# A change to a kernel

A Trainium2 kernel in raw Bass. Each change is traced through the code before it is run; then its result is given, and at the end why.

## The kernel

This version passes the check below. Parts that the changes do not touch are left out, as marked.

~~~python
from contextlib import ExitStack
import numpy as np
import concourse.bass as bass
from concourse import mybir
F32 = mybir.dt.float32
BF16 = mybir.dt.bfloat16
U16 = mybir.dt.uint16
U32 = mybir.dt.uint32
ALU = mybir.AluOpType
ACT = mybir.ActivationFunctionType
AX = mybir.AxisListType
P = 128
# ... lines 13 to 20 left out
N_EXP, TOP_K, CAP, INTER = 32, 6, 256, 176
SLOTS = N_EXP * CAP
# ... lines 23 to 30 left out
        self.sem, self.base, self.unit = sem, base, unit
    def at(self, n):
        return self.base + n * self.unit
class Signals:
# ... lines 35 to 40 left out
        sem = self.ctx.enter_context(self.nc.semaphore(name))
        self.ends[sem] = 0
        return sem
    def claim(self, name, n, unit=1, own=False):
        if own:
            sem = self.new(name)
        else:
            words = name.split("_")
            kind = words[1] if words[1] in ("d", "p", "v", "a", "g") else words[0]
            pool, at = self.shared.setdefault(kind, []), self.taken.get(kind, 0)
# ... lines 51 to 59 left out
        self.engine, self.sem, self.n = engine, sem, 0
    def mark(self, instruction):
        instruction.then_inc(self.sem, 1)
        self.n += 1
        return self.n
    def after(self, n=None):
# ... lines 66 to 70 left out
        self.bank = [ctx.enter_context(nc.psum_tensor(f"bank{i}", [P, BANK], F32)) for i in range(8)]
# ... lines 72 to 86 left out
        sem = lambda n: self.sig.claim(n, 0, own=True).sem
        self.dve = Chain(nc.vector, sem("dve_order"))
# ... lines 89 to 142 left out
def constants():
# ... lines 144 to 158 left out
    c["c_expert"] = np.tile(np.arange(N_EXP, dtype=np.float32), (P, 1))
    c["c_slot0"] = np.tile(np.arange(N_EXP, dtype=np.float32) * CAP - 1.0, (P, 1))
# ... lines 161 to 163 left out
class TernaryWeights:
    PIECE = 768
    def __init__(self, k, names, width, count, least):
        self.k, self.names, self.width, self.count, self.least = k, names, width, count, least
# ... lines 168 to 194 left out
    def means(self, v, ps):
        return v.tensor_scalar(self.m[:, :], ps[:, 0:3], 1.0 / self.count, self.least, ALU.mult, ALU.max)
# ... lines 197 to 216 left out
class Attention(Stage):
# ... lines 218 to 235 left out
    def starts(self, t, after):
        b, rest = divmod(t - after + self.LEAD, self.heads)
        return b if rest == 0 and 0 <= b < B else None
    def ended(self, t, after):
        b, rest = divmod(t - after + 1, self.heads)
        return b - 1 if rest == 0 and 0 < b <= B else None
    def eighth(self, t, after):
        g, rest = divmod(t - after + 1, 8)
        return g - 1 if rest == 0 and 0 < g <= self.NH // 8 else None
    def quad(self, t):
        q, rest = divmod(t - self.VALUES + 1, 4)
# ... lines 247 to 332 left out
    def loads(self, b):
        i, J = b % self.NST, self.J
        loads = []
        for w, stack in enumerate((self.stack_q, self.stack_k)):
            rows = self.cut[b, w].rearrange("(s j d) c n -> j (d c) s n", j=J, d=self.hd)
            for j in range(J):
                row = 64 * j + self.ROWS
                loads.append((stack[64 * j:row, i, :, :], rows[j]))
                if self.layer == 3:
                    loads.append((stack[row:row + self.MROWS, i, :, :],
                                  self.m_out[b, w].unsqueeze(1).to_broadcast([self.MROWS, self.NS, D])))
        return loads
    def rows(self, h, more=0):
        j = h % self.J
        return slice(64 * j, 64 * j + self.ROWS + self.MROWS + more), h % self.heads // self.J
# ... lines 348 to 390 left out
    def rows_of_ones(self, sp):
        sp.wait_ge(self.v_one.sem, self.v_one.at(1))
        for i in range(self.NST):
            for j in range(self.J):
                row = 64 * j + self.ROWS + self.MROWS
                sp.dma_start(self.stack_k[row:row + self.NX, i, :, :],
                             self.one16[:, :].unsqueeze(1).to_broadcast([self.NX, self.NS, D])).then_inc(self.d_one.sem, 16)
# ... lines 398 to 406 left out
    def store_cut(self, sp, b):
# ... lines 408 to 411 left out
        sp.dma_start(self.cut[b, 0, :, 0:3, :], q[:, 0:1, :].to_broadcast([P, 3, D])).then_inc(d.sem, 16)
        sp.dma_start(self.cut[b, 1, :, 0:3, :], kk[:, :, :]).then_inc(d.sem, 16)
        sp.dma_start(self.cut[b, 0, :, 3:5, :], q[:, 1:2, :].to_broadcast([P, 2, D])).then_inc(d.sem, 16)
# ... lines 415 to 439 left out
    def load_O(self, sp, b):
# ... lines 441 to 445 left out
        sp.dma_start(self.den[:, i, :], self.r_out[b].unsqueeze(1).to_broadcast([self.heads, self.hd, D])).then_inc(self.d_or[i].sem, 16)
# ... lines 447 to 490 left out
    def values(self, t, q):
        b, first = divmod(4 * q, self.heads)
# ... lines 493 to 599 left out
    def maximum(self, v, h):
        g, at = divmod(h, 8)
# ... lines 602 to 611 left out
        at = self.starts(t, 0)
# ... lines 613 to 622 left out
        at = self.starts(t, 4)
# ... lines 624 to 632 left out
        for w, what, after in ((1, "C", 7), (0, "X", 10)):
# ... lines 634 to 642 left out
        at = self.starts(t, 9)
# ... lines 644 to 650 left out
        at = self.ended(t, self.VALUES + 14)
# ... lines 652 to 661 left out
        at = self.ended(t, self.SUM)
# ... lines 663 to 671 left out
        at = self.ended(t, self.SUM + 3)
# ... lines 673 to 711 left out
    def store_maxima(self, a, g):
        b, first = divmod(8 * g, self.heads)
# ... lines 714 to 805 left out
class Combine:
    def __init__(self, k):
        self.k = k
    def allocate(self, ctx):
        self.slot = self.k.sb("slot", [P, B, TOP_K], U32, ctx)
        self.wts = self.k.sb("wts", [P, B, 8], F32, ctx)
    def signals(self):
        claim = self.k.sig.claim
        self.d_row = [claim(f"c_d_row{j}", B, 16, own=True) for j in range(TOP_K)]
        self.v_add = claim("c_v_add", B * TOP_K, own=True)
    def gather(self, g, rows, b, j):
        if b:
            g.wait_ge(self.v_add.sem, self.v_add.at(TOP_K * (b - 1) + j + 1))
        at = bass.IndirectOffsetOnAxis(ap=self.slot[:, b, j:j + 1], axis=0)
        g.indirect_dma_start(rows[:, j, :], None, self.k.obuf, at, bounds_check=SLOTS, oob_is_err=False).then_inc(self.d_row[j].sem, 16)
    def add(self, v, rows, b, j):
        X = self.k.X
        v.wait_ge(self.d_row[j].sem, self.d_row[j].at(b + 1))
        if j:
            v.wait_ge(self.v_add.sem, self.v_add.at(TOP_K * b + j))
        v.scalar_tensor_tensor(X[:, b, :], rows[:, j, :], self.wts[:, b, j:j + 1], X[:, b, :], ALU.mult, ALU.add).then_inc(self.v_add.sem, 1)
class Fp8Weights:
# ... lines 828 to 868 left out
    def centre_kv(self, v, c_):
# ... lines 870 to 874 left out
        c.mark(v.scalar_tensor_tensor(keys, self.wmean[:, c_, :].unsqueeze(2).to_broadcast([P, GROUPS1, HD1]), -1.0 / HD1, keys,
# ... lines 876 to 883 left out
        for at in (0, 4):
# ... lines 885 to 898 left out
    def centred(self, v, n):
# ... lines 900 to 910 left out
        v.scalar_tensor_tensor(rest, mean.unsqueeze(2).to_broadcast([P, heads, HD1]), -1.0 / HD1, x, ALU.mult,
# ... lines 912 to 927 left out
TILES = SLOTS // P
class MoeTop6(Stage):
    NG = 4
    GROUPS = B // NG
# ... lines 932 to 934 left out
    LEFT, HALF = INTER - P, P // 2
    W13 = 2 * P + HALF + INTER - P
    PLACES = (0, P), (HALF, HALF + INTER - P)
    def __init__(self, k, combine, fp8):
        self.k, self.combine, self.fp8 = k, combine, fp8
        self.ctx = ExitStack()
    def allocate(self):
        k, NG = self.k, self.NG
        s = lambda name, shape, dt=F32: k.sb(f"m_{name}", shape, dt, self.ctx)
        self.token = s("token", [P, TILES], U32)
        self.xe = s("xe", [P, self.R, 2, D])
        self.w13 = s("w13", [P, self.R, DC, self.W13])
        with ExitStack() as c:
            s = lambda name, shape, dt=F32: k.sb(f"m_{name}", shape, dt, c)
            self.xn, self.xnT = s("xn", [P, B, D]), s("xnT", [P, DC, B, P])
            self.gate = s("gate", [P, DC, N_EXP])
            self.tri, self.ones16, self.trif = s("tri", [P, P], BF16), s("ones16", [P, P], BF16), s("trif", [P, P])
            self.expert, self.slot0 = s("expert", [P, N_EXP]), s("slot0", [P, N_EXP])
            self.ex, self.total = s("ex", [P, NG, N_EXP]), s("total", [P, N_EXP])
# ... lines 954 to 960 stand in the diff
            self.keep, self.where = s("keep", [P, NG, N_EXP]), s("where", [P, NG, N_EXP])
            self.slotf = s("slotf", [P, B, TOP_K])
            self.stats, self.mv, self.rstd = s("stats", [P, B, 6]), s("mv", [P, B, 2]), s("rstd", [P, B])
            self.sw13, self.sw2 = s("sw13", [P, 2, DC, self.SI]), s("sw2", [P, 3, D])
            self.sg, self.hs = s("sg", [P, 2, BANK]), s("hs", [P, 2, 3, BANK])
        with ExitStack() as c:
            s = lambda name, shape, dt=F32: k.sb(f"m_{name}", shape, dt, c)
            self.fp8.allocate_staging(c)
            self.w2, self.xeT = s("w2", [P, self.R2, 2, D]), s("xeT", [P, 2, DC, CAP])
            self.he, self.sge, self.oe = s("he", [P, 2, 2, CAP]), s("sge", [P, 2, 2, CAP]), s("oe", [P, 2, 2, D])
        self.rows_in = k.xbuf.rearrange("(b p) d -> p b d", p=P)
        self.rows_out = k.obuf[0:SLOTS, :].rearrange("(e s p) d -> e p s d", e=N_EXP, p=P)
        self.signals()
    def signals(self):
        claim, G = self.k.sig.claim, self.GROUPS
        self.d_par = claim("d_par", 6, 16)
        self.d_sw = claim("d_weights", 3, 16)
        self.d_rows = claim("m_d_rows", G, 16)
        self.v_hot, self.p_who, self.v_who, self.v_token = claim("m_v_hot", G), claim("m_p_who", G + 1), claim("m_v_who", G), claim("m_v_token", 1)
        self.v_var, self.g_rstd, self.v_one = claim("v_var", 3), claim("g_rstd", 3), claim("m_v_one", 1)
        self.v_n, self.p_tr, self.a_T = claim("v_n", B), claim("p_tr", B // 2), claim("a_T", B // 2)
        self.p_lg, self.v_lg, self.a_ex, self.v_hit, self.p_cnt, self.v_cnt, self.v_slot = (
            claim(n, G) for n in ("p_lg", "v_lg", "m_a_ex", "m_v_hit", "m_p_cnt", "m_v_cnt", "m_v_slot"))
        self.p_ua, self.p_ub, self.a_sg, self.v_hs = (claim(n, 3 * G) for n in ("p_ua", "p_ub", "a_sg", "v_h"))
        self.p_dn, self.v_dn = claim("p_dn", 2 * G), claim("v_dn", 2 * G)
        E = N_EXP
# ... lines 987 to 995 left out
    def sp(self, sp):
# ... lines 997 to 1001 left out
        sp.dma_start(self.count[:, :], A["c_count"]).then_inc(self.d_par.sem, 16)
        sp.dma_start(self.lane[:, :], A["c_lane"]).then_inc(self.d_par.sem, 16)
# ... lines 1004 to 1006 left out
        for g in range(self.GROUPS):
# ... lines 1008 to 1013 left out
        sp.wait_ge(self.v_dn.sem, self.v_dn.at(2 * self.GROUPS))
# ... lines 1015 to 1017 left out
        self.fp8.load(sp, 1)
        for e in range(self.R, N_EXP):
            self.load_up(sp, e)
            self.load_down(sp, e)
            if e % 2 == 0 and 6 <= e <= 2 * len(self.fp8.cuts):
                self.fp8.load(sp, e // 2 - 1)
            if e == N_EXP - 8:
                self.fp8.load_kv(sp)
    def load_up(self, sp, e):
        r = e % self.R
        if e >= self.R:
            sp.wait_ge(self.p_eb.sem, self.p_eb.at(e - self.R + 1))
        sp.dma_start(self.w13[:, r, :, :], self.k.A["w13"][e]).then_inc(self.d_w13[r].sem, 16)
    def load_down(self, sp, e):
        A, r2 = self.k.A, e % self.R2
        if e >= self.R2:
            sp.wait_ge(self.p_ed.sem, self.p_ed.at(e - self.R2 + 1))
        sp.dma_start(self.w2[:, r2, 0, :], A["w2"][e, 0:P, :]).then_inc(self.d_w2[r2].sem, 16)
        sp.dma_start(self.w2[self.HALF:self.HALF + self.LEFT, r2, 1, :], A["w2"][e, P:INTER, :]).then_inc(self.d_w2[r2].sem, 16)
    def pe(self, t):
# ... lines 1038 to 1056 stand in the diff
            if e < N_EXP:
                self.expert_in(t, e)
            if 1 <= e <= N_EXP:
                self.expert_up(t, e - 1)
            if e >= 2:
                self.expert_down(t, e - 2)
    def transposes(self, t, g):
        for pair in range(2):
            n, b0, ps = 2 * g + pair, 4 * g + 2 * pair, self.k.bank[6 * pair]
            t.wait_ge(self.v_n.sem, self.v_n.at(b0 + 2))
            if n >= 2:
                t.wait_ge(self.a_T.sem, self.a_T.at(n - 1))
            for i in range(2):
                for c_ in range(DC):
# ... lines 1071 to 1077 stand in the diff
        for i in range(4):
            for c_ in range(DC):
                x = t.matmul(ps[:, i * N_EXP:(i + 1) * N_EXP], self.xnT[:, c_, 4 * g + i, :], self.gate[:, c_, :],
                             start=(c_ == 0), stop=(c_ == DC - 1))
        x.then_inc(self.p_lg.sem, 1)
    def counts(self, t, g):
        ps = self.at_bank_of_counts(g)
        t.wait_ge(self.v_hit.sem, self.v_hit.at(g + 1))
        if g == 0:
            t.wait_ge(self.v_one.sem, self.v_one.at(1))
        for i in range(self.NG):
            at = ps[:, i * N_EXP:(i + 1) * N_EXP]
            for m in range(i + 1):
                t.matmul(at, self.ones16[:, :], self.hit[:, g, m, :], start=(m == 0), stop=False)
# ... lines 1092 to 1101 stand in the diff
                         start=(i == 0), stop=(i == self.NG * TOP_K - 1))
        x.then_inc(self.p_who.sem, 1)
    def turn_tokens(self, t):
        t.wait_ge(self.v_who.sem, self.v_who.at(self.GROUPS))
        t.transpose(self.k.bank[0][:, 0:P], self.who[:, :], self.k.ident[:, :]).then_inc(self.p_who.sem, 1)
    def shared_up(self, t, g, n):
        u = 3 * g + n
        r, w = pieces(self.SI)[n]
# ... lines 1110 to 1115 stand in the diff
            x = t.matmul(pa[0:w, :], self.sw13[:, 0, c_, r:r + w], xg[:, c_, :], start=(c_ == 0), stop=(c_ == DC - 1))
        x.then_inc(self.p_ua.sem, 1)
        if u == 1:
            t.wait_ge(self.v_cnt.sem, self.v_cnt.at(1))
        if u >= 2:
            t.wait_ge(self.v_hs.sem, self.v_hs.at(u - 1))
        for c_ in range(DC):
            x = t.matmul(pb[0:w, :], self.sw13[:, 1, c_, r:r + w], xg[:, c_, :], start=(c_ == 0), stop=(c_ == DC - 1))
        x.then_inc(self.p_ub.sem, 1)
    def shared_down(self, t, g, pair):
        ps = self.k.bank[6 + pair]
        t.wait_ge(self.v_hs.sem, self.v_hs.at(3 * g + 3))
        if g:
            t.wait_ge(self.v_dn.sem, self.v_dn.at(2 * (g - 1) + pair + 1))
        for tt in range(2):
            for n, (r, w) in enumerate(pieces(self.SI)):
                x = t.matmul(ps[:, tt * D:(tt + 1) * D], self.hs[0:w, g % 2, n, (2 * pair + tt) * P:(2 * pair + tt + 1) * P],
                             self.sw2[0:w, n, :], start=(n == 0), stop=(n == 2))
        x.then_inc(self.p_dn.sem, 1)
    def expert_in(self, t, e):
# ... lines 1136 to 1138 left out
        if e < 2:
            t.wait_ge(self.v_dn.sem, self.v_dn.at(2 * self.GROUPS))
# ... lines 1141 to 1153 left out
        for ps, at, w, done in ((pa[:, 0:CAP], 0, P, None), (pa[0:self.W13 - 2 * P, CAP:2 * CAP], 2 * P, self.W13 - 2 * P, self.p_ea),
                                (pb[:, 0:CAP], P, P, self.p_eb)):
# ... lines 1156 to 1158 left out
                x.then_inc(done.sem, 1)
    def expert_down(self, t, e):
        i, r2 = e % 2, e % self.R2
        ps = self.k.bank[4 + i]
        t.wait_ge(self.v_he.sem, self.v_he.at(2 * e + 2))
        t.wait_ge(self.d_w2[r2].sem, self.d_w2[r2].at(2 * (e // self.R2 + 1)))
        if e >= 2:
            t.wait_ge(self.v_oe.sem, self.v_oe.at(e - 1))
        for s_ in range(2):
            for n, (lo, hi) in enumerate(self.PLACES):
                x = t.matmul(ps[:, s_ * D:(s_ + 1) * D], self.he[lo:hi, i, n, s_ * P:(s_ + 1) * P], self.w2[lo:hi, r2, n, :],
                             start=(n == 0), stop=(n == 1))
        x.then_inc(self.p_ed.sem, 1)
    def dve(self, v):
        k, c, X, G = self.k, self.k.dve, self.k.X, self.GROUPS
        for n in range(3):
            self.moments(v, n)
            if n:
                self.normalise(v, n - 1)
# ... lines 1178 to 1196 stand in the diff
                self.shared_add(v, g - 1, 1)
# ... lines 1198 to 1206 stand in the diff
        for e in range(N_EXP + 2):
            if 1 <= e <= N_EXP:
                self.expert_product(v, e - 1)
            if e >= 2:
                self.expert_copy(v, e - 2)
            n, odd = divmod(e - 2, 2)
            if not odd and 0 <= n - 2 < len(self.fp8.cuts):
                self.fp8.left(v, n - 2)
            if odd and 0 <= n - 3 < len(self.fp8.cuts):
                self.fp8.third(v, n - 3)
            if odd and 0 <= n < len(self.fp8.cuts):
                self.fp8.centred(v, n)
            if e in (N_EXP - 2, N_EXP):
                self.fp8.centre_kv(v, (e - N_EXP + 2) // 2)
    def moments(self, v, n):
        c = self.k.dve
        bs = self.PARTS[n]
        for b in bs:
            c.mark(v.bn_stats(self.stats[:, b, :], self.k.X[:, b, :]))
        c.after()
        for b in bs:
            c.mark(v.bn_aggr(self.mv[:, b, :], self.stats[:, b, :]))
        c.after()
        at = slice(bs[0], bs[-1] + 1)
        v.tensor_scalar(self.rstd[:, at], self.mv[:, at, 1], EPS, None, ALU.add).then_inc(self.v_var.sem, 1)
    def normalise(self, v, n):
        v.wait_ge(self.g_rstd.sem, self.g_rstd.at(n + 1))
        for b in self.PARTS[n]:
            v.tensor_scalar(self.xn[:, b, :], self.k.X[:, b, :], self.mv[:, b, 0:1], self.rstd[:, b:b + 1],
                            ALU.subtract, ALU.mult).then_inc(self.v_n.sem, 1)
    def spread(self, a, n):
        return a.unsqueeze(len(a.shape)).to_broadcast(list(a.shape) + [n])
    def weights(self, v, g):
        c, NG = self.k.dve, self.NG
# ... lines 1241 to 1247 stand in the diff
    def choose(self, v, g):
        c, NG = self.k.dve, self.NG
        bs, sl = range(NG * g, NG * (g + 1)), slice(NG * g, NG * (g + 1))
        wts, ntop, hot, e, hit = self.combine.wts, self.ntop, self.hot, self.ex[:, :, :], self.hit
        v.wait_ge(self.a_ex.sem, self.a_ex.at(g + 1))
        c.mark(v.tensor_reduce(ntop[:, sl, 1], e, AX.X, ALU.add))
        c.after()
        c.mark(v.reciprocal(ntop[:, sl, 1], ntop[:, sl, 1]))
        c.mark(v.scalar_tensor_tensor(e, e, FLT_MIN, e, ALU.is_ge, ALU.mult))
        c.after()
        c.mark(v.tensor_tensor(e, e, self.spread(ntop[:, sl, 1], N_EXP), ALU.mult))
        c.after()
        c.mark(v.scalar_tensor_tensor(e, e, FLT_MIN, e, ALU.is_ge, ALU.mult))
        c.after()
        for i, b in enumerate(bs):
            c.mark(v.max(wts[:, b, :], self.ex[:, i, :]))
        c.after()
        for i, b in enumerate(bs):
            c.mark(v.max_index(self.topi[:, b, :], wts[:, b, :], self.ex[:, i, :]))
        c.after()
        c.mark(v.tensor_copy(self.topf[:, sl, :], self.topi[:, sl, :]))
        c.after()
        every = self.expert[:, :].unsqueeze(1).unsqueeze(1).to_broadcast([P, NG, TOP_K, N_EXP])
        c.mark(v.tensor_tensor(hot[:, :, :, :], every, self.spread(self.topf[:, sl, 0:TOP_K], N_EXP), ALU.is_equal))
        c.after()
        v.tensor_reduce(hit[:, g, 1:1 + NG, :], hot[:, :, :, :].rearrange("p i k e -> p i e k"), AX.X, ALU.max).then_inc(self.v_hit.sem, 1)
        v.wait_ge(self.v_hit.sem, self.v_hit.at(g + 1))
        c.mark(v.tensor_reduce(self.total[:, :], hit[:, g, :, :].rearrange("p i e -> p e i"), AX.X, ALU.add))
        c.after()
        c.mark(v.tensor_copy(hit[:, g + 1, 0, :], self.total[:, :]))
    def slots(self, v, g):
        c, NG = self.k.dve, self.NG
        sl = slice(NG * g, NG * (g + 1))
        slot, hot = self.combine.slot, self.hot
        counts = self.at_bank_of_counts(g).rearrange("p (b e) -> p b e", b=NG)
        v.wait_ge(self.p_cnt.sem, self.p_cnt.at(g + 1))
        c.mark(v.tensor_scalar(self.keep[:, :, :], counts, float(CAP), None, ALU.is_le))
        v.scalar_tensor_tensor(self.where[:, :, :], counts, -float(SLOTS), self.slot0[:, :].unsqueeze(1).to_broadcast([P, NG, N_EXP]),
                               ALU.add, ALU.add).then_inc(self.v_cnt.sem, 1)
        v.wait_ge(self.v_cnt.sem, self.v_cnt.at(g + 1))
        c.mark(v.tensor_tensor(self.where[:, :, :], self.where[:, :, :], self.keep[:, :, :], ALU.mult))
        c.after()
        c.mark(v.tensor_tensor(hot[:, :, :, :], hot[:, :, :, :], self.where[:, :, :].unsqueeze(2).to_broadcast([P, NG, TOP_K, N_EXP]),
                               ALU.mult))
        c.after()
        c.mark(v.tensor_reduce(self.slotf[:, sl, :], hot[:, :, :, :], AX.X, ALU.add))
        c.after()
        v.tensor_scalar(slot[:, sl, :], self.slotf[:, sl, :], float(SLOTS), None, ALU.add).then_inc(self.v_slot.sem, 1)
    def places(self, v, g):
        c, NG = self.k.dve, self.NG
        sl = slice(NG * g, NG * (g + 1))
        slot, tile = self.combine.slot[:, sl, :], self.in_tile
        if g:
            v.wait_ge(self.p_who.sem, self.p_who.at(g))
        else:
            v.wait_ge(self.v_slot.sem, self.v_slot.at(1))
        c.mark(v.tensor_scalar(self.cut[:, 0, :, :], slot, 7, None, ALU.logical_shift_right))
        c.mark(v.tensor_scalar(self.cut[:, 1, :, :], slot, P - 1, None, ALU.bitwise_and))
# ... lines 1306 to 1319 stand in the diff
        v.wait_ge(self.p_who.sem, self.p_who.at(g + 1))
        if g:
            v.wait_ge(self.v_who.sem, self.v_who.at(g))
            v.tensor_tensor(self.who[:, :], self.who[:, :], ps, ALU.add).then_inc(self.v_who.sem, 1)
        else:
            v.tensor_copy(self.who[:, :], ps).then_inc(self.v_who.sem, 1)
    def end_tokens(self, v):
        ps, c = self.k.bank[0], self.k.dve
        v.wait_ge(self.p_who.sem, self.p_who.at(self.GROUPS + 1))
        c.mark(v.tensor_copy(self.who[:, :], ps[:, 0:P]))
        c.after()
        v.scalar_tensor_tensor(self.token[:, :], self.who[:, TILES:2 * TILES], float(P), self.who[:, 0:TILES], ALU.mult,
                               ALU.add).then_inc(self.v_token.sem, 1)
    def shared_product(self, v, g, n):
        u, w = 3 * g + n, pieces(self.SI)[n][1]
        v.wait_ge(self.a_sg.sem, self.a_sg.at(u + 1))
        v.wait_ge(self.p_ub.sem, self.p_ub.at(u + 1))
        if g >= 2:
            v.wait_ge(self.p_dn.sem, self.p_dn.at(2 * (g - 1)))
        v.tensor_tensor(self.hs[0:w, g % 2, n, :], self.sg[0:w, u % 2, :], self.k.bank[3 + 2 * (u % 2)][0:w, :],
                        ALU.mult).then_inc(self.v_hs.sem, 1)
# ... lines 1341 to 1344 left out
                        ALU.add).then_inc(self.v_dn.sem, 1)
    def expert_product(self, v, e):
        i = e % 2
        v.wait_ge(self.p_eb.sem, self.p_eb.at(e + 1))
        if e >= 2:
            v.wait_ge(self.p_ed.sem, self.p_ed.at(e - 1))
        for n, (lo, hi) in enumerate(self.PLACES):
            v.wait_ge(self.a_se.sem, self.a_se.at(2 * e + n + 1))
            v.tensor_tensor(self.he[lo:hi, i, n, :], self.sge[lo:hi, i, n, :],
                            (self.k.bank[2 * i + 1][:, 0:CAP], self.k.bank[2 * i][lo:hi, CAP:2 * CAP])[n],
                            ALU.mult).then_inc(self.v_he.sem, 1)
    def expert_copy(self, v, e):
        i = e % 2
        v.wait_ge(self.p_ed.sem, self.p_ed.at(e + 1))
        if e >= 2:
            v.wait_ge(self.d_oe[i].sem, self.d_oe[i].at(e // 2))
        v.tensor_copy(self.oe[:, i, :, :].rearrange("p s d -> p (s d)"), self.k.bank[4 + i][:, :]).then_inc(self.v_oe.sem, 1)
    def act(self, a):
        for g in range(self.GROUPS):
# ... lines 1364 to 1374 stand in the diff
            if 1 <= e <= N_EXP:
                self.expert_silu(a, e - 1)
            if e >= 3:
                self.store(a, e - 3)
            n, odd = divmod(e - 2, 2)
            if odd and 0 <= n - 2 < len(self.fp8.cuts):
                self.fp8.second(a, n - 2)
            if not odd and 0 <= n - 1 < len(self.fp8.cuts):
                self.fp8.first(a, n - 1)
            if not odd and 0 <= n < len(self.fp8.cuts):
                self.fp8.scaled(a, n)
        for i in range(2):
            a.wait_ge(self.d_oe[i].sem, self.d_oe[i].at(N_EXP // 2))
    def copy_T(self, a, g):
        for pair in range(2):
            n, b0 = 2 * g + pair, 4 * g + 2 * pair
            a.wait_ge(self.p_tr.sem, self.p_tr.at(n + 1))
            a.copy(self.xnT[:, :, b0:b0 + 2, :], self.k.bank[6 * pair][:, :].rearrange("p (c b t) -> p c b t", c=DC, b=2)).then_inc(self.a_T.sem, 1)
    def exp(self, a, g):
        a.wait_ge(self.v_lg.sem, self.v_lg.at(g + 1))
        a.activation(self.ex[:, :, :], self.ex[:, :, :], ACT.Exp).then_inc(self.a_ex.sem, 1)
    def shared_silu(self, a, g, n):
        u, w = 3 * g + n, pieces(self.SI)[n][1]
        a.wait_ge(self.p_ua.sem, self.p_ua.at(u + 1))
        if u >= 2:
            a.wait_ge(self.v_hs.sem, self.v_hs.at(u - 1))
        a.activation(self.sg[0:w, u % 2, :], self.k.bank[2 + 2 * (u % 2)][0:w, :], ACT.Silu).then_inc(self.a_sg.sem, 1)
# ... lines 1402 to 1418 left out
    def pool(self, g):
# ... lines 1420 to 1425 left out
        g.wait_ge(self.d_rows.sem, self.d_rows.at(self.GROUPS))
        for e in range(N_EXP):
# ... lines 1428 to 1434 left out
class MoeTop2(Stage):
    NE, HC, LIMIT, NG = 8, 2, 7.0, 4
    GROUPS = B // NG
    REGION = B * P
    NT = (2 * REGION + NE * (P - 1)) // P
# ... lines 1440 to 1446 left out
    def allocate(self):
        NE, NG, HC, NT = self.NE, self.NG, self.HC, self.NT
        s = lambda name, shape, dt=F32: self.k.sb(f"n_{name}", shape, dt, self.ctx)
        self.xn, self.xnT = s("xn", [P, B, D]), s("xnT", [P, 2, DC, NG, P])
        self.wr, self.expert, self.tile = s("wr", [P, DC, NE]), s("expert", [P, N_EXP]), s("tile", [P, 2, NT])
# ... lines 1452 to 1456 left out
        self.hit, self.before = s("hit", [P, B, NE], BF16), s("before", [P, B + 1, NE], BF16)
        self.where, self.region = s("where", [P, B, NE]), s("region", [P, 2, NE])
        self.slotf, self.slot, self.place = s("slotf", [P, B, 2]), s("slot", [P, B, 2], U32), s("place", [P, B, 2], U32)
# ... lines 1460 to 1469 left out
    def signals(self):
        claim, G, NT = self.k.sig.claim, self.GROUPS, self.NT
# ... lines 1472 to 1476 left out
        self.v_one, self.v_var, self.g_rstd, self.v_n = claim("n_v_one", 1), claim("v_var", G), claim("g_rstd", G), claim("v_n", G)
        self.p_tr, self.a_T = claim("p_tr", 2 * G), claim("a_T", 2 * G)
        self.p_lg, self.v_lg, self.v_df, self.a_df, self.v_hit, self.p_cnt, self.v_cnt, self.v_slot = (
            claim(n, G) for n in ("p_lg", "v_lg", "n_v_df", "n_a_df", "n_v_hit", "n_p_cnt", "n_v_cnt", "n_v_slot"))
# ... lines 1481 to 1485 left out
    def clear(self, sp):
        k, n = self.k, 8
        rows = self.rows_in.rearrange("(e p n r) d -> e p n (r d)", e=self.NE, p=P, n=n)
        for e in range(self.NE):
            sp.dma_start(rows[e], k.zero[:, :].unsqueeze(1).to_broadcast([P, n, FILL])).then_inc(self.d_clear.sem, 16)
# ... lines 1491 to 1505 left out
    def pe(self, t):
        t.wait_ge(self.d_par.sem, self.d_par.at(4))
        for g in range(self.GROUPS + 2):
            if g < self.GROUPS:
                self.transposes(t, g)
            if 1 <= g <= self.GROUPS:
                self.logits(t, g - 1)
            if g >= 2:
                self.counts(t, g - 2)
# ... lines 1515 to 1527 left out
    def transposes(self, t, g):
        t.wait_ge(self.v_n.sem, self.v_n.at(g + 1))
        for pair in range(2):
            n, b0, ps = 2 * g + pair, 4 * g + 2 * pair, self.k.bank[pair]
            if g:
                t.wait_ge(self.a_T.sem, self.a_T.at(n - 1))
# ... lines 1534 to 1537 left out
    def logits(self, t, g):
        ps = self.k.bank[2 + g % 2]
        t.wait_ge(self.a_T.sem, self.a_T.at(2 * g + 2))
        if g >= 2:
            t.wait_ge(self.v_lg.sem, self.v_lg.at(g - 1))
# ... lines 1543 to 1546 left out
        x.then_inc(self.p_lg.sem, 1)
    def counts(self, t, g):
        ps = self.k.bank[4 + g % 2][:, 0:self.NG * self.NE]
        flat = lambda a: a.rearrange("p b e -> p (b e)")
        t.wait_ge(self.v_hit.sem, self.v_hit.at(g + 1))
        if g == 0:
            t.wait_ge(self.v_one.sem, self.v_one.at(1))
        if g >= 2:
            t.wait_ge(self.v_cnt.sem, self.v_cnt.at(g - 1))
        t.matmul(ps, self.ones16[:, :], flat(self.before[:, 4 * g:4 * g + 4, :]), start=True, stop=False)
        t.matmul(ps, self.tri[:, :], flat(self.hit[:, 4 * g:4 * g + 4, :]), start=False, stop=True).then_inc(self.p_cnt.sem, 1)
    def totals(self, t):
        t.matmul(self.k.bank[6][:, 0:self.NE], self.ones16[:, :], self.before[:, B, :], start=True, stop=True).then_inc(self.p_all.sem, 1)
    def rows_T(self, t, j):
        ps = self.k.bank[j % 2]
        t.wait_ge(self.d_xe[j % self.RX].sem, self.d_xe[j % self.RX].at(j // self.RX + 1))
        if j < 2:
            t.wait_ge(self.a_T.sem, self.a_T.at(2 * self.GROUPS))
# ... lines 1565 to 1569 left out
    def up(self, t, j, e):
# ... lines 1571 to 1574 left out
        if j < 2:
            t.wait_ge(self.v_lg.sem, self.v_lg.at(self.GROUPS))
# ... lines 1577 to 1582 left out
    def hidden_T(self, t, j):
        ps = self.k.bank[4 + j % 2]
        t.wait_ge(self.v_h.sem, self.v_h.at(j + 1))
        if j < 2:
            t.wait_ge(self.v_cnt.sem, self.v_cnt.at(self.GROUPS))
# ... lines 1588 to 1603 left out
    def dve(self, v):
# ... lines 1605 to 1607 left out
        for g in range(self.GROUPS + 2):
            if g < self.GROUPS:
                self.normalise(v, g)
            if g + 2 < self.GROUPS:
                self.moments(v, g + 2)
            if 1 <= g <= self.GROUPS:
                self.choose(v, g - 1)
# ... lines 1615 to 1617 left out
        for i in range(self.NT + 3):
# ... lines 1619 to 1622 left out
            if i == 1:
                self.places(v)
# ... lines 1625 to 1636 left out
    def constants(self, v):
# ... lines 1638 to 1644 left out
        c.mark(v.tensor_tensor(self.upto[:, :, :], e.unsqueeze(1).to_broadcast([P, NE, NE]), e.unsqueeze(2).to_broadcast([P, NE, NE]),
# ... lines 1646 to 1655 left out
    def choose(self, v, g):
        c, NE, NG, top, pr = self.k.dve, self.NE, self.NG, self.top, self.pr
        bs, sl = range(NG * g, NG * (g + 1)), slice(NG * g, NG * (g + 1))
        lg = self.lg[:, g % 2]
        v.wait_ge(self.p_lg.sem, self.p_lg.at(g + 1))
        v.tensor_copy(lg.rearrange("p b e -> p (b e)"), self.k.bank[2 + g % 2][:, 0:NG * NE]).then_inc(self.v_lg.sem, 1)
        v.wait_ge(self.v_lg.sem, self.v_lg.at(g + 1))
        for i, b in enumerate(bs):
            c.mark(v.max(top[:, b, :], lg[:, i, :]))
        c.after()
        for i, b in enumerate(bs):
            c.mark(v.max_index(self.topi[:, b, :], top[:, b, :], lg[:, i, :]))
        v.tensor_tensor(pr[:, 0, sl], top[:, sl, 1], top[:, sl, 0], ALU.subtract).then_inc(self.v_df.sem, 1)
        c.after()
        c.mark(v.tensor_copy(self.topf[:, sl, 0:2], self.topi[:, sl, 0:2]))
        c.after()
        c.mark(v.tensor_tensor(self.hot[:, sl, 0, :], self.expert[:, 0:NE].unsqueeze(1).to_broadcast([P, NG, NE]),
                               self.topf[:, sl, 0].unsqueeze(2).to_broadcast([P, NG, NE]), ALU.is_equal))
        c.mark(v.tensor_tensor(self.hot[:, sl, 1, :], self.expert[:, 0:NE].unsqueeze(1).to_broadcast([P, NG, NE]),
                               self.topf[:, sl, 1].unsqueeze(2).to_broadcast([P, NG, NE]), ALU.is_equal))
        c.after()
        c.mark(v.tensor_tensor(self.hit[:, sl, :], self.hot[:, sl, 0, :], self.hot[:, sl, 1, :], ALU.add))
        for b in bs:
            c.after()
            x = v.tensor_tensor(self.before[:, b + 1, :], self.before[:, b, :], self.hit[:, b, :], ALU.add)
            if b == bs[-1]:
                x.then_inc(self.v_hit.sem, 1)
            else:
                c.mark(x)
        v.wait_ge(self.v_hit.sem, self.v_hit.at(g + 1))
# ... lines 1686 to 1692 left out
    def slots(self, v, g):
        c, NG, NE, sl = self.k.dve, self.NG, self.NE, slice(4 * g, 4 * g + 4)
        v.wait_ge(self.p_cnt.sem, self.p_cnt.at(g + 1))
        v.tensor_tensor(self.where[:, sl, :], self.k.bank[4 + g % 2][:, 0:NG * NE].rearrange("p (b e) -> p b e", b=NG),
                        self.region[:, 0, :].unsqueeze(1).to_broadcast([P, NG, NE]), ALU.add).then_inc(self.v_cnt.sem, 1)
        v.wait_ge(self.v_cnt.sem, self.v_cnt.at(g + 1))
        self.by_expert(v, sl, self.where[:, sl, :])
        v.tensor_copy(self.slot[:, sl, :], self.slotf[:, sl, :]).then_inc(self.v_slot.sem, 1)
    def layout(self, v):
# ... lines 1702 to 1708 left out
        c.mark(v.tensor_tensor(self.upto[:, :, :], self.upto[:, :, :], n.unsqueeze(1).to_broadcast([P, NE, NE]), ALU.mult))
# ... lines 1710 to 1713 left out
        c.mark(v.tensor_tensor(self.past[:, :, :], self.incl[:, 0:NE - 1].unsqueeze(1).to_broadcast([P, NT, NE - 1]),
                               self.tile[:, 0, :].unsqueeze(2).to_broadcast([P, NT, NE - 1]), ALU.is_le))
        c.after()
        c.mark(v.tensor_reduce(self.ownf[:, :], self.past[0:1, :, :], AX.X, ALU.add))
        c.mark(v.tensor_tensor(self.pastw[:, :, :], self.past[:, :, :], tiles[:, 1, 0:NE - 1].unsqueeze(1).to_broadcast([P, NT, NE - 1]),
# ... lines 1719 to 1726 left out
    def places(self, v):
        c, NE, pr = self.k.dve, self.NE, self.pr
        before = self.tiles[:, 2, :]
        c.mark(v.tensor_tensor(before, self.incl[:, :], self.tiles[:, 0, :], ALU.subtract))
        c.after()
        c.mark(v.scalar_tensor_tensor(before, before, float(P), self.region[:, 0, :], ALU.mult, ALU.subtract))
        c.after()
        c.mark(v.tensor_scalar(before, before, -1.0, None, ALU.add))
        c.after()
        c.mark(v.tensor_tensor(self.where[:, :, :], self.where[:, :, :], before.unsqueeze(1).to_broadcast([P, B, NE]), ALU.add))
        c.after()
        self.by_expert(v, slice(0, B), self.where[:, :, :])
        v.tensor_copy(self.place[:, :, :], self.slotf[:, :, :]).then_inc(self.v_place.sem, 1)
        v.wait_ge(self.a_df.sem, self.a_df.at(self.GROUPS))
        c.mark(v.tensor_scalar(pr[:, 0, :], pr[:, 1, :], 1.0, None, ALU.add))
        c.after()
        c.mark(v.reciprocal(pr[:, 2, :], pr[:, 0, :]))
        c.after()
        c.mark(v.tensor_tensor(pr[:, 3, :], pr[:, 1, :], pr[:, 2, :], ALU.mult))
        c.after()
# ... lines 1747 to 1768 left out
    def act(self, a):
        for g in range(self.GROUPS + 1):
            if g < self.GROUPS:
                self.copy_T(a, g)
            if g >= 1:
                self.exp(a, g - 1)
# ... lines 1775 to 1781 left out
    def copy_T(self, a, g):
        for pair in range(2):
            n = 2 * g + pair
            a.wait_ge(self.p_tr.sem, self.p_tr.at(n + 1))
            if g >= 2:
                a.wait_ge(self.p_lg.sem, self.p_lg.at(g - 1))
            a.copy(self.xnT[:, g % 2, :, 2 * pair:2 * pair + 2, :],
                   self.k.bank[pair][:, :].rearrange("p (c b t) -> p c b t", c=DC, b=2)).then_inc(self.a_T.sem, 1)
    def exp(self, a, g):
        sl = slice(self.NG * g, self.NG * (g + 1))
        a.wait_ge(self.v_df.sem, self.v_df.at(g + 1))
        a.activation(self.pr[:, 1, sl], self.pr[:, 0, sl], ACT.Exp).then_inc(self.a_df.sem, 1)
# ... lines 1794 to 1808 left out
    def pool(self, g):
        for n in range(self.GROUPS):
# ... lines 1811 to 1814 left out
        for b in range(B):
            if b % 4 == 0:
                g.wait_ge(self.v_slot.sem, self.v_slot.at(b // 4 + 1))
# ... lines 1818 to 1844 left out
class Bitnet(Stage):
    I, IC = I2, I2 // P
# ... lines 1847 to 1850 left out
        I = self.I
# ... lines 1852 to 1861 left out
    def signals(self):
# ... lines 1863 to 1865 left out
        self.v_rx, self.a_rx, self.v_xq, self.p_xT, self.a_xT = (claim(n, B) for n in ("b_v_rx", "b_a_rx", "b_v_xq", "p_tr", "a_T"))
# ... lines 1867 to 2038 left out
class TernaryFfn(Stage):
    NG, HT = 4, HT3
# ... lines 2041 to 2054 left out
    def signals(self):
        claim, NG, HT = self.k.sig.claim, self.NG, self.HT
        self.v_var, self.g_rstd, self.v_n = claim("v_var", 1), claim("g_rstd", 1), claim("v_n", B)
        self.p_tr, self.a_T = claim("p_tr", B // 2), claim("a_T", B // 2)
# ... lines 2059 to 2077 left out
    def transposes(self, t, g, pair):
        m, b0, ps = 2 * g + pair, 4 * g + 2 * pair, self.k.bank[6 + pair]
        t.wait_ge(self.v_n.sem, self.v_n.at(b0 + 2))
        if g:
            t.wait_ge(self.a_T.sem, self.a_T.at(m - 1))
# ... lines 2083 to 2159 left out
    def first_rest(self, v, m):
        g, n = divmod(m, self.HT)
# ... lines 2162 to 2165 left out
    def last_part(self, v, m):
        g, n = divmod(m, self.HT)
# ... lines 2168 to 2191 left out
    def copies(self, a, g):
        flat = lambda x: x.rearrange("p c t -> p (c t)")
        for pair in range(2):
# ... lines 2195 to 2197 left out
            a.copy(self.xf[:, g % 2, :, pair * D:(pair + 1) * D],
                   self.k.bank[6 + pair][:, :].rearrange("p (c t) -> p c t", c=DC)).then_inc(self.a_T.sem, 1)
            yield
        a.wait_ge(self.a_T.sem, self.a_T.at(2 * g + 2))
# ... lines 2202 to 2214 left out
    def first_part(self, a, m):
        g, n = divmod(m, self.HT)
# ... lines 2217 to 2220 left out
    def second_part(self, a, m):
        g, n = divmod(m, self.HT)
# ... lines 2223 to 2227 left out
class Fp8Attention(Stage):
# ... lines 2229 to 2238 left out
    def __init__(self, k, combine, fp8, top2):
# ... lines 2240 to 2243 left out
        for w in self.steps():
            b, v = divmod(w - self.PRE, 8)
            self.made[w] = []
            items = [((0, name, n), bank) for name, n, bank in self.BEFORE.get(w, [])]
# ... lines 2248 to 2264 left out
    def kind(item):
        return {"v": "V", "vx": "V", "o": "O"}.get(item[1], "N")
# ... lines 2267 to 2270 left out
    def batch(self, w, ahead):
        b, v = divmod(w - self.PRE - ahead, 8)
        return b if v == 0 and 0 <= b < B else None
    def heads(self, w):
        return [x for x in self.made.get(w, []) if self.kind(x) == "N"]
# ... lines 2276 to 2278 left out
    def late(self, w):
        return [x for x in self.made.get(w, []) if x not in self.early(w)]
    def allocate(self):
# ... lines 2282 to 2292 left out
        self.rows = s("rows", [P, TOP_K, D])
# ... lines 2294 to 2297 left out
    def signals(self):
        claim, NU = self.k.sig.claim, self.NU
        count = {c: sum(self.kind(x) == c for x in self.items) for c in "NVO"}
# ... lines 2301 to 2305 left out
        self.p_turn, self.a_turn = claim("p_tr", len(self.turn_of)), claim("a_T", len(self.turn_of))
        self.p_pj = claim("p_ua", len(self.items))
        self.a_sq, self.v_hv, self.v_hn = claim("a_sg", count["N"]), claim("f_v_hv", count["N"]), claim("f_v_hn", count["N"])
        self.g_hr, self.a_V, self.v_out = claim("f_g_hr", count["N"]), claim("f_a_V", count["V"]), claim("v_dn", count["O"])
# ... lines 2310 to 2362 left out
    def scores(self, t, u):
        b, v = divmod(u, 8)
        cross, n = divmod(v, 4)
# ... lines 2366 to 2374 left out
    def values(self, t, u):
        b, v = divmod(u, 8)
        cross, n = divmod(v, 4)
        t.wait_ge(self.a_turn.sem, self.a_turn.at(self.turn_of["P", u] + 1))
# ... lines 2379 to 2421 left out
    def dve(self, v):
# ... lines 2423 to 2426 left out
        for w in self.steps():
# ... lines 2428 to 2432 left out
            for x in self.made.get(w - 1, []):
# ... lines 2434 to 2449 left out
    def prepare(self, v, w):
        c = self.k.dve
        b = self.batch(w, self.MOMENTS)
        if b is not None:
            v.wait_ge(self.combine.v_add.sem, self.combine.v_add.at(TOP_K * (b + 1)))
# ... lines 2455 to 2474 left out
        for j in range(TOP_K):
# ... lines 2476 to 2523 left out
    def scale_heads(self, v, item):
# ... lines 2525 to 2531 left out
        v.tensor_tensor(by_head(self.raw[:, r, :]), by_head(self.bank_of[item][:, :]),
                        self.factors(item).unsqueeze(2).to_broadcast([P, self.HPB, HD1]), ALU.mult).then_inc(self.v_hn.sem, 1)
# ... lines 2534 to 2554 left out
        at = lambda x: x.rearrange("p (r n) -> p r n", r=3)
# ... lines 2556 to 2601 left out
            a.wait_ge(self.p_turn.sem, self.p_turn.at(self.turn_of["P", u - 3] + 1))
# ... lines 2603 to 2606 left out
    def smooth(self, a, u):
        v, ps = u % 8, self.k.bank[7]
        a.wait_ge(self.p_o.sem, self.p_o.at(u + 1))
        if u >= self.NCB:
            b, last = divmod(u - self.NCB, 8)
# ... lines 2612 to 2645 left out
    def pool(self, g):
        for w in self.steps():
# ... lines 2648 to 2657 left out
            for j in range(TOP_K):
# ... lines 2659 to 2679 left out
    def round_z(self, g, b):
        zb, zm, zq = self.z_flat(b)
        g.wait_ge(self.v_zm.sem, self.v_zm.at(b + 1))
        if b + 1 < B:
            g.wait_ge(self.combine.v_add.sem, self.combine.v_add.at(TOP_K * (b + 1) + 4))
# ... lines 2685 to 2691 left out
    def divide(self, g, u):
        pm = self.Pm[:, u % 3, :].rearrange("p (h t) -> p h t", h=self.HPB)
        g.wait_ge(self.v_rs.sem, self.v_rs.at(u + 1))
        g.tensor_tensor(pm, pm, self.rs[:, u % 3, :].unsqueeze(2).to_broadcast([P, self.HPB, P]), ALU.mult).then_inc(self.g_P.sem, 1)
# ... lines 2696 to 2830 left out
~~~

## The check

Each version is built for the chip and then run in the instruction-level simulator with its race detector on. The run must end, and the outputs must be finite and agree with the reference within bounds. A version can fail by a data race, a semaphore race, a deadlock, NaN or inf, wrong values, a read of memory that it has not written, or a refusal by the build. The simulator fills memory that was never written with NaN and refuses most reads of bytes that still belong to an earlier tile.

## Change 1, to the kernel above

~~~diff
--- before.py
+++ after.py
@@ -954,7 +954,7 @@
             self.topi, self.topf, self.ntop = s("topi", [P, B, 8], U32), s("topf", [P, B, 8]), s("ntop", [P, B, 2])
             self.hot = s("hot", [P, NG, TOP_K, N_EXP])
             self.hit = s("hit", [P, self.GROUPS + 1, 1 + NG, N_EXP], BF16)
-            self.count, self.lane = s("count", [P, P]), s("lane", [P, 1])
+            self.count, self.count16, self.lane = s("count", [P, P]), s("count16", [P, P], BF16), s("lane", [P, 1])
             self.cut, self.cutf = s("cut", [P, 2, NG, TOP_K], U32), s("cutf", [P, 2, NG, TOP_K])
             self.in_tile, self.at_place = s("in_tile", [P, NG, TOP_K, 2, TILES], BF16), s("at_place", [P, NG, TOP_K, P], BF16)
             self.who = s("who", [P, P])
@@ -1038,19 +1038,22 @@
         t.wait_ge(self.d_par.sem, self.d_par.at(6))
         for g in range(self.GROUPS):
             self.transposes(t, g)
+            if g == 2:
+                self.counts(t, 0)
             self.logits(t, g)
-            if g == 1:
-                self.counts(t, 0)
         t.wait_ge(self.d_sw.sem, self.d_sw.at(3))
+        self.shared_up(t, 0, 0)
         for g in range(self.GROUPS):
-            self.shared_up(t, g, 0)
+            more = g + 1 < self.GROUPS
             self.shared_up(t, g, 1)
-            if g + 1 < self.GROUPS:
+            self.tokens(t, g)
+            if more:
                 self.counts(t, g + 1)
-            self.tokens(t, g)
-            if g + 1 == self.GROUPS:
+            self.shared_up(t, g, 2)
+            if more:
+                self.shared_up(t, g + 1, 0)
+            else:
                 self.turn_tokens(t)
-            self.shared_up(t, g, 2)
             self.shared_down(t, g, 0)
             self.shared_down(t, g, 1)
         for e in range(N_EXP + 2):
@@ -1071,7 +1074,7 @@
                     x = t.transpose(ps[:, (c_ * 2 + i) * P:(c_ * 2 + i + 1) * P], self.xn[:, b0 + i, c_ * P:(c_ + 1) * P], self.k.ident[:, :])
             x.then_inc(self.p_tr.sem, 1)
     def at_bank(self, g):
-        return self.k.bank[1 if g else 7][:, g * self.NG * N_EXP:(g + 1) * self.NG * N_EXP]
+        return self.k.bank[{0: 7, 1: 4}.get(g, 1)][:, g * self.NG * N_EXP:(g + 1) * self.NG * N_EXP]
     def logits(self, t, g):
         ps = self.at_bank(g)
         t.wait_ge(self.a_T.sem, self.a_T.at(2 * g + 2))
@@ -1092,10 +1095,14 @@
             x = t.matmul(at, self.tri[:, :], self.hit[:, g, i + 1, :], start=False, stop=True)
         x.then_inc(self.p_cnt.sem, 1)
     def at_bank_of_counts(self, g):
-        return self.k.bank[5 if g == 0 else 0][:, g * self.NG * N_EXP:(g + 1) * self.NG * N_EXP]
+        return self.k.bank[1 if g else 5][:, 0:self.NG * N_EXP]
     def tokens(self, t, g):
         ps = self.k.bank[0]
         t.wait_ge(self.v_hot.sem, self.v_hot.at(g + 1))
+        if g:
+            t.wait_ge(self.v_who.sem, self.v_who.at(g))
+        else:
+            t.wait_ge(self.a_T.sem, self.a_T.at(2 * self.GROUPS))
         for i in range(self.NG * TOP_K):
             b, j = divmod(i, TOP_K)
             x = t.matmul(ps[:, 0:P], self.in_tile[:, b, j, :, :].rearrange("p m n -> p (m n)"), self.at_place[:, b, j, :],
@@ -1110,6 +1117,8 @@
         pa, pb = self.k.bank[2 + 2 * (u % 2)], self.k.bank[3 + 2 * (u % 2)]
         xg = self.xnT[:, :, 4 * g:4 * g + 4, :].rearrange("p c b t -> p c (b t)")
         t.wait_ge(self.a_T.sem, self.a_T.at(2 * g + 2))
+        if u == 1:
+            t.wait_ge(self.v_lg.sem, self.v_lg.at(2))
         if u >= 2:
             t.wait_ge(self.a_sg.sem, self.a_sg.at(u - 1))
         for c_ in range(DC):
@@ -1178,19 +1187,18 @@
         self.normalise(v, 2)
         v.wait_ge(self.d_par.sem, self.d_par.at(6))
         c.mark(v.tensor_copy(self.tri[:, :], self.trif[:, :]))
+        c.mark(v.tensor_copy(self.count16[:, :], self.count[:, :]))
         c.mark(v.memset(self.hit[:, 0, 0, :], 0.0))
         v.tensor_copy(self.ones16[:, :], k.ones[:, :]).then_inc(self.v_one.sem, 1)
         self.weights(v, 0)
         self.choose(v, 0)
         self.slots(v, 0)
+        self.places(v, 0)
+        self.weights(v, 1)
+        self.choose(v, 1)
+        self.shared_product(v, 0, 0)
         for g in range(G):
             more = g + 1 < G
-            if more:
-                self.weights(v, g + 1)
-            self.shared_product(v, g, 0)
-            if more:
-                self.choose(v, g + 1)
-            self.places(v, g)
             self.shared_product(v, g, 1)
             if g:
                 self.shared_add(v, g - 1, 0)
@@ -1198,9 +1206,15 @@
             self.gather_tokens(v, g)
             if more:
                 self.slots(v, g + 1)
+            self.shared_product(v, g, 2)
+            if more:
+                self.places(v, g + 1)
+                self.shared_product(v, g + 1, 0)
             else:
                 self.end_tokens(v)
-            self.shared_product(v, g, 2)
+            if g + 2 < G:
+                self.weights(v, g + 2)
+                self.choose(v, g + 2)
         self.shared_add(v, G - 1, 0)
         self.shared_add(v, G - 1, 1)
         self.fp8.parameters(v)
@@ -1241,7 +1255,7 @@
         sl = slice(NG * g, NG * (g + 1))
         ntop, e = self.ntop, self.ex[:, :, :]
         lg = self.at_bank(g).rearrange("p (b e) -> p b e", b=NG)
-        v.wait_ge(self.p_lg.sem, self.p_lg.at(self.GROUPS if g else 1))
+        v.wait_ge(self.p_lg.sem, self.p_lg.at(self.GROUPS if g >= 2 else g + 1))
         c.mark(v.tensor_reduce(ntop[:, sl, 0], lg, AX.X, ALU.max))
         c.after()
         v.tensor_tensor(e, lg, self.spread(ntop[:, sl, 0], N_EXP), ALU.subtract).then_inc(self.v_lg.sem, 1)
@@ -1306,14 +1320,18 @@
         c.after()
         c.mark(v.tensor_copy(self.cutf[:, :, :, :], self.cut[:, :, :, :]))
         c.after()
-        count = lambda n: self.count[:, 0:n].unsqueeze(1).unsqueeze(1).to_broadcast([P, NG, TOP_K, n])
-        c.mark(v.tensor_tensor(tile[:, :, :, 0, :], count(TILES), self.spread(self.cutf[:, 0, :, :], TILES), ALU.is_equal))
+        c.mark(v.tensor_tensor(tile[:, :, :, 0, :], self.count[:, 0:TILES].unsqueeze(1).unsqueeze(1).to_broadcast([P, NG, TOP_K, TILES]), self.spread(self.cutf[:, 0, :, :], TILES), ALU.is_equal))
         c.after()
         for i in range(NG):
             c.mark(v.tensor_scalar(tile[:, i, :, 1, :], tile[:, i, :, 0, :], float(NG * g + i), None, ALU.mult))
         c.after()
         c.mark(v.tensor_scalar(tile[:, :, :, 0, :], tile[:, :, :, 0, :], self.lane[:, 0:1], None, ALU.mult))
-        v.tensor_tensor(self.at_place[:, :, :, :], count(P), self.spread(self.cutf[:, 1, :, :], P), ALU.is_equal).then_inc(self.v_hot.sem, 1)
+        for n in range(NG * TOP_K):
+            i, j = divmod(n, TOP_K)
+            x = v.tensor_scalar(self.at_place[:, i, j, :], self.count16[:, :], self.cutf[:, 1, i, j:j + 1], None, ALU.is_equal)
+            if n < NG * TOP_K - 1:
+                c.mark(x)
+        x.then_inc(self.v_hot.sem, 1)
         c.after()
     def gather_tokens(self, v, g):
         ps = self.k.bank[0][:, 0:P]
@@ -1364,11 +1382,15 @@
             self.copy_T(a, g)
             if g == 1:
                 self.exp(a, 0)
+        self.exp(a, 1)
+        self.shared_silu(a, 0, 0)
         for g in range(self.GROUPS):
+            self.shared_silu(a, g, 1)
+            self.shared_silu(a, g, 2)
             if g + 1 < self.GROUPS:
-                self.exp(a, g + 1)
-            for n in range(3):
-                self.shared_silu(a, g, n)
+                self.shared_silu(a, g + 1, 0)
+            if g + 2 < self.GROUPS:
+                self.exp(a, g + 2)
         for e in range(N_EXP + 3):
             if e < N_EXP:
                 self.copy_xeT(a, e)
~~~

### Trace

1. The hunks in order.
 - Allocation: adds `count16` [P, P] BF16, 256 bytes per partition.
 - `pe`: `counts(0)` moves between `transposes(2)` and `logits(2)`. `shared_up(0,0)` is hoisted. Each trip becomes `shared_up(g,1)`, `tokens(g)`, `counts(g+1)`, `shared_up(g,2)`, `shared_up(g+1,0)`, then both `shared_down`.
 - `at_bank`: logits go to bank 7 (g=0), bank 4 (g=1) and bank 1 (others).
 - `at_bank_of_counts`: bank 5 for g=0, else bank 1, columns 0:128.
 - `tokens`: gains waits on `v_who` or `a_T`.
 - `shared_up`: gains `v_lg.at(2)` for u=1.
 - `dve`: writes `count16` and reorders `weights`, `choose`, `slots`, `places` and `shared_product`.
 - `weights`: `p_lg` wait becomes g+1 for g<2.
 - `places`: `at_place` is built by 24 `tensor_scalar` instructions.
 - `act`: `exp` and `shared_silu` are reordered.

2. Sizes. `at_bank` for the last g ends at column 128·GROUPS within a 512-column bank, and `token`/`in_tile` fit TILES = 64. The figures agree with GROUPS = 4 and B = 16, which is used below.

3. Can bank 4 collide? `logits(1)` writes it and `weights(1)` reads it. The next writer is `shared_up(0,1)`, u=1, pa = bank 4. It waits `v_lg.at(2)`, which the second of the two reads in `weights(1)` raises, after a `c.after()` on the first. Bank 5: u=1 still waits `v_cnt.at(1)`. Both are ordered.

4. Bank 1 holds logits(2) in columns 256:384, logits(3) in 384:512 and the later counts in 0:128. A `start=True` in `counts` clears written bits over the bank, but not the data, as the Trainium skill's PSUM page states; the logits groups are already closed. On engine overlap: `counts(1)` is finished before `slots(1)` passes `p_cnt.at(2)`, and `weights(2)` follows that. `counts(2)` waits `v_hit.at(3)`, raised by `choose(2)` after `weights(2)` has read. `counts(3)` against `weights(3)` runs the same way, through `v_hit.at(4)`. No overlap there.

5. Bank 0: `tokens(0)` waits `a_T.at(8)`, so every transpose copy has finished. `tokens(g)` waits `v_who.at(g)`, so `gather_tokens(g-1)` has read. `turn_tokens` waits `v_who.at(4)`. Bank 6 and bank 7 under `shared_down(0, ·)` are covered by `v_hs.at(3)`, which lies after `weights(0)` and the copies.

6. Deadlock? PE stops at `counts(0)` for `v_hit.at(1)`. That needs `exp(0)` on ACT, which follows `copy_T(1)`; `transposes(0)` and `transposes(1)` are already issued and `p_lg` is 1. It proceeds. `exp(1)` follows `copy_T(3)`, which needs `transposes(3)`, after `counts(0)` and `logits(2)`: reachable. Trip g=0: `shared_up(0,1)` needs `v_lg` 2; `tokens(0)` needs `v_hot` 1; `counts(1)` needs `v_hit` 2; `shared_up(0,2)` needs `v_hs` 1; `shared_up(1,0)` needs `v_hs` 2. DVE supplies these in that order, with `a_sg` 1 and 2 from ACT. Trip g=1: product(2,0) needs `p_dn.at(2)`, from `shared_down(0)`, issued before `shared_up(1,1)`. `exp(3)` follows silu(2,0), and `weights(3)` follows product(2,0). The last trip asks for no missing group. No cycle.

7. New operands: `count16` holds integers 0 to 127 in bf16, exact; `cutf` gives an fp32 [P, 1] scalar, which the Vector engine page permits beside a bf16 stream. `count16` is written and marked long before `places(0)`, with many `c.after()` calls between. Only the last of the 24 raises `v_hot`, the others are earlier on the in-order queue. Rewriting `at_place` in `places(g)` is guarded by `p_who.at(g)`.

8. `hot` is overwritten by `choose(g+2)` only after `slots(g+1)` has consumed it. `hs` for product(g+1,0) is guarded by `p_dn.at(2*g)` when g+1 ≥ 2. `ex` is rewritten by `weights` only after the previous `choose`.

9. What orders `places(g)` after `slots(g)`? `slots` ends with `v.tensor_scalar(slot[:, sl, :], ...).then_inc(self.v_slot.sem, 1)`; it is not marked on the DVE chain. `places` begins:
 `if g: v.wait_ge(self.p_who.sem, self.p_who.at(g))`
 `else: v.wait_ge(self.v_slot.sem, self.v_slot.at(1))`
and its first instruction reads `slot` by `logical_shift_right`. For g=0 the `v_slot` wait closes the matter. For g≥1 there is no `v_slot` wait.

10. Before the change, between `slots(1)` and `places(1)` stood `weights(2)` and `choose(2)`, whose `c.after()` calls wait for DVE marks issued later than the `slot` write. For the last group, product(3,0) waited for `p_ub.at(10)`, and PE had passed `shared_down(2)`, hence `v_hs.at(9)`, raised by product(2,2) after `slots(3)`. So each read was ordered indirectly.

11. After the change the DVE order in trip g=0 is `gather_tokens(0)`, `slots(1)`, `shared_product(0,2)`, `places(1)`. The product waits `a_sg.at(3)` and `p_ub.at(3)`: silu u=2 and `shared_up(0,2)`, whose waits are `v_hs.at(1)`, `a_sg.at(1)` and, earlier on PE, `v_hit.at(2)`. None follows `v_slot.at(2)`. `p_who.at(1)` was already met in `gather_tokens(0)`. No `c.after()` stands before the read in `places(1)`. The same holds for `places(2)` and `places(3)`.

12. Does queue order suffice? One product lies between. The Trainium skill's Vector engine page says the drain does not make a same-engine read-after-write safe and that a semaphore is needed; it also reports that one intervening operation removed the stale read in a measurement, which concerns values and is not an ordering. The kernel itself waits on its own DVE semaphores for such pairs, for instance `v_who.at(g)` before `gather_tokens` rereads `who`, a whole trip later. So a detector that asks for an ordering finds none for `slot`.

13. Weighing: banks, progress, dtypes and other buffers close. The open item is the write of `slot` by `slots(1)` against its read by `places(1)`, present on every schedule since no wait links them. Values would probably come out right, so the detector is expected to speak first. The forecast is a data race on `slot`.

Verdict before the run: it fails with a data race (chance of passing: 13 in 100).

### Result

The version failed with a data race.

~~~text
RaceCondition: Single-core race (core 0)
READ(slot) without proper synchronization with prior op WRITE(slot) which is DVE instruction #586, but this READ is only synchronized with DVE instructions through #585.
Prior Instruction I-19482 : DVE TensorScalarPtr wait:S[dve_order]>=181 out=[dt.uint32@slot_set+24:[[96, 128], [1, 24]]] in=[dt.float32@m_slotf_set+24:[[96, 128], [1, 24]], 8192] op0=AluOpType.add reverse0=False op1=AluOpType.bypass reverse1=False apply_transpose=False is_tensor_scalar_addr=False is_scalar_tensor_tensor=False is_tensor_tensor_scan=False negate_second_output=False  update:S[m_v_slot_9]++1
Current Instruction I-19487 : DVE TensorScalarPtr wait:S[a_p_m_0]>=97 out=[dt.uint32@m_cut_set:[[48, 128], [1, 24]]] in=[dt.uint32@slot_set+24:[[96, 128], [1, 24]], 7] op0=AluOpType.logical_shift_right reverse0=False op1=AluOpType.bypass reverse1=False apply_transpose=False is_tensor_scalar_addr=False is_scalar_tensor_tensor=False is_tensor_tensor_scan=False negate_second_output=False  update:S[dve_order]++1
~~~

## Trying a fix

Step 9, with steps 10 and 11, found this: `WRITE(slot)`, I-19482, ends `slots(1)`; `READ(slot)`, I-19487, opens `places(1)`, byte offset 24 in both. It is DVE instruction #586, ordering reaches #585. The repair must wait for `v_slot.at(g + 1)` in every `places(g)`, covering groups 2 and 3 too.

~~~diff
--- before.py
+++ after.py
@@ -1314,6 +1314,5 @@
         if g:
             v.wait_ge(self.p_who.sem, self.p_who.at(g))
-        else:
-            v.wait_ge(self.v_slot.sem, self.v_slot.at(1))
+        v.wait_ge(self.v_slot.sem, self.v_slot.at(g + 1))
         c.mark(v.tensor_scalar(self.cut[:, 0, :, :], slot, 7, None, ALU.logical_shift_right))
         c.mark(v.tensor_scalar(self.cut[:, 1, :, :], slot, P - 1, None, ALU.bitwise_and))
~~~

Each `places(g)` now waits for the increment on the last instruction of `slots(g)`, while the `p_who` wait still guards `in_tile` and `at_place`. The producer stands earlier on the same queue and `v_slot` is claimed for all groups, so neither a cycle nor a wrong count follows. No space is added. The remaining risk is a second fault in the reordered PSUM banks or shared products; their printed waits close, so a pass is likely. Chance of passing: 88 in 100.

The patched version passed the check.

The pass confirms that the added wait closes the fault and that nothing behind it fails in the simulator; the patched version was not run on a chip. The patch cures it and gives up no part of the change. "byte offset 24 in both" is false: `slot` is uint32 with a row of 96 elements, so the offset is 24 elements, or 96 bytes. The waits for groups 2 and 3 were not tested alone.

## Why change 1 failed

The deciding rule is that a same-engine read-after-write on DVE needs a wait or an explicit drain between the two; the Trainium skill's Vector engine page says that the drain after each op does not make it safe. Before the change, for groups 1 and 2, the `c.after()` calls of `weights` and `choose` for the next group waited on DVE marks issued after the write, so they covered it; for group 3 the wait of `shared_product(v, 3, 0)` on `p_ub` did so, as step 10 traces. That page also measured that one intervening DVE operation removed the stale read, and one stands here. Harm on a chip is therefore unclear; not run.

The trace in hindsight. The forecast was right. Steps 9 to 11 decided it, and step 12's reading that one intervening product does not satisfy the detector held.

Step 6 is false in two details. The first is "`p_lg` is 1". When PE stops at `counts(0)`, `logits(0)` and `logits(1)` are both issued, so `p_lg` reaches 2; `weights(0)` needs only 1, so the progress argument stands. The second is that the DVE supplies the counts "in that order": `places(0)` raises `v_hot` 1 before `weights(1)` raises `v_lg` 2. Neither needs PE to have passed the wait on the other, so progress is again unaffected.

The patched version passed with the new bank, token and ordering code otherwise unaltered, which settles the doubts of steps 3 to 8 for the simulator. The equal gaps claimed for `places(2)` and `places(3)` follow from the code but were not reported. Step 2 rested on a batch count B whose defining line is not printed (`GROUPS = B // NG` is); the message's row of 96 fits B = 16.

To carry over. When a reorder brings a DVE reader close behind its DVE writer, list the waits of the instructions moved out from between them, and check, for every group and not just the first, that between writer and reader there is still an explicit drain or a wait that can pass only once the writer has finished: on the writer's own increment, on that of a later compute instruction of the same engine, or on one that another engine raises after waiting for either.
